# A change to a kernel

A Trainium2 kernel in Tile. Each change is traced through the code before it is run; then its result is given, and at the end why.

## The inputs

The reference program's inputs, by name, type and shape:

~~~text
x: float32 [1, 128, 256]
ctx_768: float32 [1, 12544, 192]
L0_xattn_Wq: float32 [256, 256]
L0_xattn_bq: float32 [256]
L0_xattn_Wk: float32 [192, 256]
L0_xattn_bk: float32 [256]
L0_xattn_Wv: float32 [192, 256]
L0_xattn_bv: float32 [256]
L0_xattn_W1: float32 [256, 512]
L0_xattn_b1: float32 [512]
L0_xattn_W2: float32 [512, 256]
L0_xattn_b2: float32 [256]
L0_attn_c_attn_w: float32 [256, 768]
L0_attn_c_attn_b: float32 [768]
L0_attn_c_proj_w: float32 [256, 256]
L0_attn_c_proj_b: float32 [256]
L0_ffn_Wg: float32 [256, 8]
L0_ffn_bg: float32 [8]
L0_ffn_W1: float32 [8, 256, 1024]
L0_ffn_b1: float32 [8, 1024]
L0_ffn_W2: float32 [8, 1024, 256]
L0_ffn_b2: float32 [8, 256]
L1_xattn_Wq: float32 [256, 1024]
L1_xattn_Wk: float32 [192, 1024]
L1_xattn_Wv: float32 [192, 1024]
L1_xattn_Wo: float32 [1024, 256]
L1_xattn_bo: float32 [256]
L1_attn_W: float32 [256, 256]
L1_ffn_router_kernel_DE: float32 [256, 8]
L1_ffn_kernel_gating_EDF: float32 [8, 256, 512]
L1_ffn_kernel_up_EDF: float32 [8, 256, 512]
L1_ffn_kernel_down_EFD: float32 [8, 512, 256]
~~~

## The kernel

This version passes the check below. Parts that the changes do not touch are left out, as marked.

~~~python
from contextlib import ExitStack, contextmanager
import concourse.bass as bass
import concourse.tile as tile
from concourse import mybir
from concourse.masks import make_identity
from concourse._compat import with_exitstack
F32 = mybir.dt.float32
AF = mybir.ActivationFunctionType
ALU = mybir.AluOpType
AX = mybir.AxisListType
P = 128
D = 256
C = 192
SK = 12544
NH = 16
NE = 8
KB = 512
SB = 1024
RING = 28
EPS = 1e-5
ROW_BV, ROW_XB2, ROW_AV, ROW_PROJ, ROW_BO, ROW_BG = 0, 256, 512, 768, 1024, 1280
ROWS = 1288
COL_BQ, COL_BK, COL_XB1, COL_AQK, COL_B1 = 0, 2, 4, 8, 12
COLS = 76
@with_exitstack
def perceiver(ctx: ExitStack, tc: tile.TileContext, a: dict, out: bass.AP):
    nc = tc.nc
    const = ctx.enter_context(tc.tile_pool(name="const", bufs=1))
    ring = ctx.enter_context(tc.tile_pool(name="ring", bufs=RING))
    xp = ctx.enter_context(tc.tile_pool(name="xp", bufs=2))
    small = ctx.enter_context(tc.tile_pool(name="small", bufs=4))
    banks = {}
    @contextmanager
    def psum_pool(name, w):
        with tc.tile_pool(name=name, bufs=2, space=bass.MemoryType.PSUM) as pool:
            banks["pool"], banks["w"] = pool, w
            yield pool
    def ps_s(name):
        return banks["pool"].tile([P, 2, KB], F32, tag="s", name=name)
    def ps_w(name):
        return banks["pool"].tile([P, KB], F32, tag="w", name=name, bufs=banks["w"])
    def slot(name):
        return ring.tile([P, 2 * KB], F32, tag="p", name=name)
    def slot_weight(name, ap):
        k, n = ap.shape
        t = slot(name)[:, : (k // P) * n].rearrange("p (c n) -> p c n", n=n)
        nc.sync.dma_start(t, ap.rearrange("(c p) n -> p c n", p=P))
        return t
    ps_wide, ps_t, ps_mm = ps_s, ps_w, ps_w
    def weight(pool, name, ap, tag=None):
        k, n = ap.shape
        t = pool.tile([P, k // P, n], F32, tag=tag or name, name=name)
        nc.sync.dma_start(t, ap.rearrange("(c p) n -> p c n", p=P))
        return t
    def context_weight(pool, name, ap):
        n = ap.shape[1]
        lo = pool.tile([P, n], F32, tag=name + "_lo", name=name + "_lo")
        hi = pool.tile([P, n], F32, tag=name + "_hi", name=name + "_hi")
        nc.sync.dma_start(lo, ap[0:P, :])
        nc.sync.dma_start(hi[0:64, :], ap[P:C, :])
        nc.sync.dma_start(hi[64:P, :], ap[P:C, :])
        return lo, hi
    ident = const.tile([P, P], F32, name="ident")
    make_identity(nc, ident)
    ones = const.tile([P, P], F32, name="ones")
    nc.gpsimd.memset(ones, 1.0)
    headmask = const.tile([P, 8], F32, name="headmask")
# ... lines 68 to 76 left out
    parity = const.tile([P, 2], F32, name="parity")
# ... lines 78 to 81 left out
    causal = const.tile([P, P], F32, name="causal")
# ... lines 83 to 87 left out
    rank = const.tile([P, NE], F32, name="rank")
    for e in range(NE):
        nc.gpsimd.memset(rank[:, e : e + 1], float(NE - e))
    eps = const.tile([P, 1], F32, name="eps")
    nc.gpsimd.memset(eps, EPS)
    rows = const.tile([1, ROWS], F32, name="rows")
    cols = const.tile([P, COLS], F32, name="cols")
    def add_row(ps, off, n, start=False, rows=rows):
        nc.tensor.matmul(ps, ones[0:1, :], rows[0:1, off : off + n], start=start, stop=True)
    def layernorm(x, name, bank=None):
        stats = small.tile([P, nc.vector.BN_STATS_DIM], F32, tag="bnst", name=name + "_st")
        nc.vector.bn_stats(stats, x)
        mv = small.tile([P, nc.vector.BN_AGGR_DIM], F32, tag="bnmv", name=name + "_mv")
        nc.vector.bn_aggr(mv, stats)
        std = small.tile([P, 1], F32, tag="std", name=name + "_std")
        nc.scalar.activation(std, mv[:, 1:2], AF.Sqrt, bias=eps)
        rstd = small.tile([P, 1], F32, tag="rstd", name=name + "_rstd")
        nc.vector.reciprocal(rstd, std)
        xn = xp.tile([P, D], F32, tag="xn", name=name)
        nc.vector.tensor_scalar(xn, x, mv[:, 0:1], rstd, ALU.subtract, ALU.mult)
        return xn, transposed(xp, xn, 2, name + "T", tag="xnT", bank=bank)
    def transposed(pool, t, n, name, tag, bank=None, **kw):
        tT = pool.tile([P, n, P], F32, tag=tag, name=name, **kw)
        for g in range(0, n, 4):
            m = min(4, n - g)
            pt = ps_t(f"{name}_ps{g}") if bank is None else bank
            for i in range(m):
                nc.tensor.transpose(pt[:, i * P : (i + 1) * P], t[:, (g + i) * P : (g + i + 1) * P], ident)
            nc.vector.tensor_copy(tT[:, g : g + m, :].rearrange("p c n -> p (c n)"), pt[:, : m * P])
        return tT
    def residual(x, ps, name):
        y = xp.tile([P, D], F32, tag="x", name=name)
        nc.vector.tensor_tensor(y, ps, x, ALU.add)
        return y
    def block_diagonal(pool, qT, chunk, qbd):
        nc.vector.tensor_tensor(
            qbd[:, 8 * chunk : 8 * chunk + 8, :],
            qT.unsqueeze(1).to_broadcast([P, 8, P]),
            headmask.unsqueeze(2).to_broadcast([P, 8, P]),
            ALU.mult,
        )
    def normalised(pool, acc, hd, name):
        rden = small.tile([P, NH], F32, tag="rden", name=name + "_rden")
        nc.vector.reciprocal(rden, acc[:, :, hd])
        o = pool.tile([P, NH, hd], F32, tag="o", name=name)
        nc.vector.tensor_tensor(
            o, acc[:, :, 0:hd], rden.unsqueeze(2).to_broadcast([P, NH, hd]), ALU.mult
        )
        return o.rearrange("p h d -> p (h d)")
    NS = (SK + SB - 1) // SB
    def load_context(pool, name, s, bufs, queue=None):
# ... lines 139 to 141 left out
        lo = pool.tile([P, SB], F32, tag="ctx_lo", name=name + "_lo", bufs=bufs)
        hi = pool.tile([P, SB // 2], F32, tag="ctx_hi", name=name + "_hi", bufs=bufs)
        queue = queue or nc.sync
        queue.dma_start(lo[:, :n], a["ctxT"][0:P, k0 : k0 + n])
        for r in range(2):
            queue.dma_start(
                hi[64 * r : 64 * r + 64, :h], a["ctxT"][P:C, k0 + r * h : k0 + (r + 1) * h]
            )
        return lo, hi, h
    def project_keys(name, wk, cx, j, bank=None):
        lo, hi, h = cx
        ps = [(bank or ps_w)(f"{name}_{r}") for r in range(2)]
        js = slice(j * P, (j + 1) * P)
        def tiled():
            for r in range(2):
                rs = slice(64 * r, 64 * r + 64)
                nc.tensor.matmul(ps[r][:, :h], wk[1][rs, js], hi[rs, :h], start=True, stop=False)
        def whole(r):
            nc.tensor.matmul(ps[r][:, :h], wk[0][:, js], lo[:, r * h : (r + 1) * h], start=False, stop=True)
        return ps, tiled, whole
    def project_values(name, wv, cx, j, bank=None):
        lo, hi, h = cx
        ps = [(bank or ps_w)(f"{name}_{r}") for r in range(2)]
        js = slice(j * P, (j + 1) * P)
        def tiled():
            for kc in range(h // P):
                ks = slice(kc * P, (kc + 1) * P)
                for r in range(2):
                    rs = slice(64 * r, 64 * r + 64)
                    nc.tensor.matmul(
                        ps[r][:, ks], hi[rs, ks], wv[1][rs, js], start=(kc == 0), stop=False,
                        skip_group_check=True,
                    )
        def whole(r):
            for kc in range(h // P):
                nc.tensor.matmul(
                    ps[r][:, kc * P : (kc + 1) * P], lo[:, r * h + kc * P : r * h + (kc + 1) * P],
                    wv[0][:, js], start=False, stop=True, skip_group_check=True,
                )
        return ps, tiled, whole
    def turned(pt, src):
        m = src.shape[1]
        for i in range(m):
            nc.tensor.transpose(pt[:, i * P : (i + 1) * P], src[:, i, :], ident)
        return pt[:, : m * P].rearrange("p (m q) -> p m q", q=P)
    def spread_column(dst, col):
        nc.tensor.transpose(dst, col.to_broadcast([P, P]), ident)
    def evacuated(i, dst, src):
        if i:
            nc.scalar.copy(dst, src)
        else:
            nc.vector.tensor_copy(dst, src)
    def router(logits, name):
        nmax = small.tile([P, 1], F32, tag="r_nmax", name=name + "_nmax")
        nc.vector.tensor_reduce(nmax, logits, AX.X, ALU.max, negate=True)
        pr = small.tile([P, NE], F32, tag="r_e", name=name + "_e")
        nc.scalar.activation(pr, logits, AF.Exp, bias=nmax)
        tot = small.tile([P, 1], F32, tag="r_tot", name=name + "_tot")
        nc.vector.tensor_reduce(tot, pr, AX.X, ALU.add)
        rtot = small.tile([P, 1], F32, tag="r_rtot", name=name + "_rtot")
        nc.vector.reciprocal(rtot, tot)
        prob = small.tile([P, NE], F32, tag="r_p", name=name + "_p")
        nc.vector.tensor_scalar(prob, pr, rtot, None, ALU.mult)
        best = []
        for i in range(2):
            m = small.tile([P, 1], F32, tag=f"r_m{i}", name=f"{name}_m{i}")
            nc.vector.tensor_reduce(m, prob, AX.X, ALU.max)
            at = small.tile([P, NE], F32, tag=f"r_at{i}", name=f"{name}_at{i}")
            nc.vector.scalar_tensor_tensor(at, prob, m, rank, ALU.is_equal, ALU.mult)
            first = small.tile([P, 1], F32, tag=f"r_first{i}", name=f"{name}_first{i}")
            nc.vector.tensor_reduce(first, at, AX.X, ALU.max)
            oh = small.tile([P, NE], F32, tag=f"r_oh{i}", name=f"{name}_oh{i}")
            nc.vector.tensor_scalar(oh, at, first, None, ALU.is_equal)
            best.append((m, oh))
            if i == 0:
                rest = small.tile([P, NE], F32, tag="r_rest", name=name + "_rest")
                nc.vector.scalar_tensor_tensor(rest, oh, -2.0, prob, ALU.mult, ALU.add)
                prob = rest
        return best
    def combined(best, ws, scale, name):
        w = small.tile([P, NE], F32, tag="r_w", name=name + "_w")
        nc.vector.tensor_scalar(w, best[0][1], ws[0], None, ALU.mult)
        w2 = small.tile([P, NE], F32, tag="r_w2", name=name + "_w2")
        nc.vector.scalar_tensor_tensor(w2, best[1][1], ws[1], w, ALU.mult, ALU.add)
        w3 = small.tile([P, NE], F32, tag="r_w3", name=name + "_w3")
        nc.vector.tensor_scalar(w3, w2, scale, None, ALU.mult)
        return w3
    with tc.tile_pool(name="l0w", bufs=1) as lw:
        x = xp.tile([P, D], F32, tag="x", name="x0")
        nc.sync.dma_start(x, a["x"][0])
        xwk = context_weight(lw, "xwk", a["L0_xattn_Wk"])
        nc.sync.dma_start(cols, a["cols"])
        xwq = slot_weight("xwq", a["L0_xattn_Wq"])
        xwv = context_weight(lw, "xwv", a["L0_xattn_Wv"])
        with tc.tile_pool(name="l0x", bufs=1) as work, ExitStack() as ps0:
            pp = ps0.enter_context(psum_pool("ps0", 2))
            AHEAD, LAG = 4, 13
            NV = 5
            sbs = [(j, s) for j in range(2) for s in range(NS)]
            groups = [(m, g) for m, (j, s) in enumerate(sbs) for g in range(min(SB, SK - s * SB) // 256)]
            per_octet = len(groups) // 2
            first = [t % per_octet % 10 == 0 for t in range(len(groups))]
            last = [t + 1 == len(groups) or first[t + 1] for t in range(len(groups))]
            range_of, start_of = [], []
            for t in range(len(groups)):
                if first[t]:
                    start_of.append(t)
                range_of.append(len(start_of) - 1)
            last_of = [t for t in range(len(groups)) if last[t]]
            kTs, ps, mx, spreads, kept, os, deferred = {}, {}, {}, {}, {}, {}, {}
            vs = [work.tile([P, 8, 152], F32, name=f"x0_v{i}") for i in range(NV)]
            for v in vs:
                nc.gpsimd.memset(v[:, :, 0:136].rearrange("p k (h d) -> p k h d", d=17)[:, :, :, 16:17], 1.0)
                nc.gpsimd.memset(v[:, :, 136:152], 1.0)
            NR = len(start_of)
            accs = work.tile([P, NR, 8, 17], F32, name="x0_accs")
            negmax = work.tile([P, NR, 8], F32, name="x0_negmax")
            ctxs = {}
            qz = work.tile([P, 2, 2, P], F32, name="x0_qz")
            def queries(j, xnT, pq):
                for c in range(2):
                    nc.tensor.matmul(
                        pq[:, :P], xwq[:, c, j * P : (j + 1) * P], xnT[:, c, :], start=(c == 0), stop=(c == 1)
                    )
                qT = work.tile([P, P], F32, tag="qT", name=f"x0_qT{j}")
                nc.vector.tensor_scalar(
                    qT, pq[:, :P], cols[:, COL_BQ + j : COL_BQ + j + 1], 0.25, ALU.add, ALU.mult
                )
                for u in range(2):
                    nc.vector.tensor_scalar(qz[:, j, u, :], qT, parity[:, u : u + 1], None, ALU.mult)
            def bank_m(name):
                return pp.tile([P, KB], F32, tag="m", name=name, bufs=1)
            def bank_o(name):
                return pp.tile([P, KB], F32, tag="o", name=name, bufs=1)
            def spare(name):
                return bank_o(name) if name.endswith("_1") else bank_m(name)
            def behind(t):
                return ((1, 2), (3, 4), (5, 6), (7,))[t] if t < 4 else (t + AHEAD,)
            def pieces(t):
                if t >= len(groups):
                    return []
                m, g = groups[t]
                j, s = sbs[m]
                if g == 0:
                    ctxs[m] = load_context(work, f"x0_ctx{m}", s, 2, None if m else nc.scalar)
                    kTs[m] = work.tile([P, SB], F32, tag="kT", name=f"x0_kT{m}", bufs=3)
                lo, hi, h = ctxs[m]
                v = vs[m % NV]
                bias = cols[:, COL_BK + j : COL_BK + j + 1]
                work_of = {"k": ([], [], []), "v": ([], [], [])}
                filling = t < LAG - 1 + AHEAD
                def keys_out(r, src):
                    dst = kTs[m][:, r * h : (r + 1) * h]
                    if filling:
                        nc.scalar.activation(dst, src[:, :h], AF.Identity, bias=bias)
                    else:
                        nc.vector.tensor_scalar(dst, src[:, :h], bias, None, ALU.add)
                def values_out(r, src):
                    n = h // P
                    dst = v[:, r * n : (r + 1) * n, 0:136].rearrange("p k (h d) -> p k h d", d=17)[:, :, :, 0:16]
                    evacuated(filling, dst, src[:, :h].rearrange("p (k h d) -> p k h d", h=8, d=16))
                def first_half(kind, make, w, evacuate):
                    bank = spare if kind == "v" and m < 2 else None
                    unit = make(f"x0_{kind}{m}", w, ctxs[m], j, bank)
                    tiled, whole, out = work_of[kind]
                    tiled.append(unit[1])
                    whole.append(lambda: unit[2](0))
                    out.append(lambda: evacuate(0, unit[0][0]))
                    deferred[m, kind] = lambda: unit[2](1), lambda: evacuate(1, unit[0][1])
                def second_half(kind):
                    for part, f in zip(work_of[kind][1:], deferred.pop((m, kind))):
                        part.append(f)
                short = s == NS - 1
                if g == 0:
                    first_half("k", project_keys, xwk, keys_out)
                if g == 1 or short:
                    second_half("k")
                if g == 2 or short:
                    first_half("v", project_values, xwv, values_out)
                if g == 3 or short:
                    second_half("v")
                return [f for kind in "kv" for part in work_of[kind] for f in part]
            def scores(t):
                m, g = groups[t]
                st = [ps_s(f"x0_s{t}_{k}") for k in range(2)]
                for c in range(2):
                    ks = slice((2 * g + c) * P, (2 * g + c + 1) * P)
                    for i in range(4):
                        rs = slice(32 * i, 32 * i + 32)
                        nc.tensor.matmul(
                            st[i // 2][:, i % 2, 256 * c : 256 * c + 256], kTs[m][rs, ks],
                            qz[rs, sbs[m][0]].rearrange("p u q -> p (u q)"), start=True, stop=True,
                        )
                return st
            def keep(t, st):
                b = range_of[t]
                ps[t] = [slot(f"x0_p{t}_{k}") for k in range(2)]
                if t == start_of[b] + 1:
                    mx[b] = work.tile([P, 2, 2, KB], F32, tag="mx", name=f"x0_mx{b}")
                for k in range(2):
# ... lines 342 to 346 left out
                    if b:
                        nc.vector.tensor_tensor(m, st[1 - k], old, ALU.max)
                if b == 0 and not first[t]:
                    for k in range(2):
                        m = mx[b][:, k]
                        new, old = (ps[i][k].rearrange("p (a n) -> p a n", a=2) for i in (t, t - 1))
                        nc.vector.tensor_tensor(m, new, old if t == 1 else m, ALU.max)
            def fold(b):
                spreads[b] = work.tile([P, 4, 256], F32, tag="spread", name=f"x0_spread{b}", bufs=2)
                for k in (1, 0):
                    dst, m = spreads[b][:, 2 * k : 2 * k + 2], mx[b][:, k].rearrange("p a (c n) -> p a c n", c=2)
                    if last_of[b] - start_of[b] < 9:
                        nc.vector.tensor_reduce(dst, m.rearrange("p a c n -> p a n c"), AX.X, ALU.max)
                    else:
                        nc.vector.tensor_tensor(dst, m[:, :, 0], m[:, :, 1], ALU.max)
            def range_maximum(b):
                for k in (1, 0):
                    free = last_of[b] + 1 - LAG + 2 >= start_of[b] - 1
                    pt = bank_m(f"x0_mt{b}_1") if k and free else ps_w(f"x0_mt{b}_{k}")
                    for a in range(2):
                        for u in range(2):
                            n0 = (2 * a + u) * P
                            nc.tensor.transpose(pt[:, n0 : n0 + P], spreads[b][:, 2 * k + a, u * P : (u + 1) * P], ident)
                    nc.vector.tensor_reduce(
                        negmax[:, b].rearrange("p (u i) -> p i u", u=2)[:, 2 * k : 2 * k + 2],
                        pt.rearrange("p (a u q) -> p a u q", a=2, u=2), AX.X, ALU.max, negate=True,
                    )
            def range_spread(b):
                pbs = [x.rearrange("p (a n) -> p a n", a=2) for x in (ps_w(f"x0_mb{b}"), bank_m(f"x0_m{b}"))]
                kept[b] = pbs
                for k in range(2):
                    for i in range(2):
                        for u in range(2):
                            h = 4 * u + 2 * k + i
                            spread_column(pbs[k][:, i, u * P : (u + 1) * P], negmax[:, b, h : h + 1])
                return pbs
            def range_spread_out(b, pbs):
                for k in range(2):
                    n = 2 - k
                    nc.scalar.copy(spreads[b][:, 2 * k : 2 * k + n], pbs[k][:, :n])
            def shares(t):
                if range_of[t] == NR - 1:
                    return 1, 0
                return (2, 1) if t + LAG - 1 < len(groups) else (2, 0)
            def shift(engine, t, k, banks, by):
                if banks.stop > banks.start:
                    v = ps[t][k].rearrange("p (a c n) -> p a c n", a=2, c=2)[:, banks]
                    n = banks.stop - banks.start
                    engine.tensor_tensor(v, v, by[:, banks].unsqueeze(2).to_broadcast([P, n, 2, 256]), ALU.add)
            def shifted_gpsimd(t):
                for k in range(2):
                    shift(nc.gpsimd, t, k, slice(0, shares(t)[k]), spreads[range_of[t]][:, 2 * k :])
            def shifted_vector(t):
                for k in range(2):
                    shift(nc.vector, t, k, slice(shares(t)[k], 2), kept[range_of[t]][k])
            def exponent(t, k):
                nc.scalar.activation(ps[t][k], ps[t][k], AF.Exp)
            def attend(t):
                m, g = groups[t]
                b = range_of[t]
                if first[t]:
                    os[b] = bank_o(f"x0_o{b}")
                p = ps.pop(t)
                v = vs[m % NV]
                for c in range(2):
                    for u in range(2):
                        for i in range(4):
                            n0 = KB * (i % 2) + 256 * c + P * u
                            nc.tensor.matmul(
                                os[b][32 * i : 32 * i + 32, u * P : (u + 1) * P],
                                v[:, 2 * g + c, 17 * (2 * i + u) : 17 * (2 * i + u) + 32],
                                p[i // 2][:, n0 : n0 + P],
                                start=(first[t] and c == 0 and u == 0), stop=(last[t] and c == 1),
                                skip_group_check=True,
                            )
            def collected(b):
                oT = work.tile([P, 2, P], F32, tag="oT", name=f"x0_oT{b}", bufs=1)
                nc.vector.tensor_copy(oT.rearrange("p u q -> p (u q)"), os.pop(b)[:, 0:256])
                return oT
            def gather(b, oT):
                pt = turned(ps_w(f"x0_ot{b}"), oT)
                nc.vector.tensor_copy(
                    accs[:, b].rearrange("p (u i) d -> p u i d", u=2),
                    pt.rearrange("p u (i d) -> p u i d", i=4)[:, :, :, 0:17],
                )
            with tc.manual_schedule():
                for f in pieces(0):
                    f()
                early = ps_s("x0_early")
                _, xnT = layernorm(x, "ln0", early[:, 0])
                queries(0, xnT, early[:, 1])
                oTs = {}
                spread_at = {max(l + 2, l0 + LAG - 2): b for b, (l0, l) in enumerate(zip(start_of, last_of))}
                for t in range(len(groups) + LAG + 1):
                    e, o = t - LAG + 1, t - LAG
                    e = e if 0 <= e < len(groups) else None
                    o = o if 0 <= o < len(groups) else None
                    st = scores(t) if t < len(groups) else None
                    ended = range_of[t - 1] if 1 <= t < len(groups) + 1 and last[t - 1] else None
                    b = spread_at.get(t)
                    spread = range_spread(b) if b is not None else None
                    if e is not None:
                        shifted_gpsimd(e)
                        if first[e]:
# ... lines 451 to 453 left out
                    if spread:
                        range_spread_out(b, spread)
                    if e is not None:
                        for k in range(2):
                            exponent(e, k)
                    if ended is not None:
                        fold(ended)
                    if 0 <= t - LAG + 2 < len(groups) and not first[t - LAG + 2]:
                        shifted_vector(t - LAG + 2)
                    ahead = [f for n in behind(t) for f in pieces(n)]
                    same = False
                    if o is not None and ahead:
                        (m, g), (mo, go) = groups[t + AHEAD], groups[o]
                        short = sbs[m][1] == NS - 1
                        same = m % NV == mo % NV and (short or g == 3 or (g == 2 and go < 2))
                    for f in () if same else ahead:
                        f()
                    if o is not None:
                        attend(o)
                        if last[o]:
                            oTs[range_of[o]] = collected(range_of[o])
                    for f in ahead if same else ():
                        f()
                    if ended is not None:
                        range_maximum(ended)
                    if t == 5:
                        queries(1, xnT, bank_m("x0_pq1"))
                    elif t == 8:
                        nc.sync.dma_start(rows, a["rows"])
                    if t > LAG and last[t - LAG - 1]:
                        g = range_of[t - LAG - 1]
                        gather(g, oTs.pop(g))
            ps0.close()
            ctx.enter_context(psum_pool("ps1", 4))
            with tc.manual_schedule():
                xw1 = slot_weight("xw1", a["L0_xattn_W1"])
                xw2 = slot_weight("xw2", a["L0_xattn_W2"])
                pb = ps_mm("bvb_ps")
                add_row(pb[:, :D], ROW_BV, D, start=True)
                kw = slot("k0_wk_lo"), slot("k0_wk_hi")
                nc.sync.dma_start(kw[0], a["L1_xattn_Wk"][0:P, :])
# ... lines 495 to 497 left out
                def load_pair(n):
                    hi = slot(f"k0_hi{n}")
                    for s in range(n, min(n + 2, NS)):
                        k0, h = s * SB, min(SB, SK - s * SB) // 2
                        lo = slot(f"k0_lo{s}")
                        nc.sync.dma_start(lo[:, : 2 * h], a["ctxT"][0:P, k0 : k0 + 2 * h])
                        hs = hi[:, (s - n) * KB : (s - n) * KB + h]
                        for r in range(2):
                            nc.sync.dma_start(
                                hs[64 * r : 64 * r + 64, :], a["ctxT"][P:C, k0 + r * h : k0 + (r + 1) * h]
                            )
                        pairs[s] = lo, hs, h
                def first_keys():
                    out = None
                    for s in range(NS):
                        if out:
                            out()
                        h = pairs[s][2]
                        pk, tiled, whole = project_keys(f"k0_{s}", kw, pairs[s], 0)
                        firstk[s] = slot(f"k0_{s}")
                        tiled()
                        yield
                        whole(0)
                        yield
                        whole(1)
                        def out(s=s, h=h, pk=pk):
                            for r in range(2):
                                nc.scalar.copy(firstk[s][:, r * h : (r + 1) * h], pk[r][:, :h])
# ... lines 526 to 528 left out
                def fill(n):
                    for i in range(n):
                        next(steps, None)
# ... lines 532 to 540 left out
                allneg = small.tile([P, 2, 8], F32, tag="allneg", name="x0_allneg")
# ... lines 542 to 556 left out
                for j in range(2):
                    rden = small.tile([P, 8], F32, tag="rden", name=f"x0_rden{j}")
# ... lines 559 to 578 left out
                for f in range(4):
                    nc.vector.tensor_scalar(
                        hT[:, f, :], ph[:, f * P : (f + 1) * P], cols[:, COL_XB1 + f : COL_XB1 + f + 1], 0.0,
                        ALU.add, ALU.max,
                    )
                fill(1)
                py = ps_mm("x0_py")
                for f in range(4):
                    nc.tensor.matmul(py[:, :D], hT[:, f, :], xw2[:, f, :], start=(f == 0), stop=False)
                add_row(py[:, :D], ROW_XB2, D)
                x = residual(x, py[:, :D], "x1")
                fill(3)
                _, xnT = layernorm(x, "ln1")
        def expert_weights(e):
            return (
                [slot_weight(f"f0_w1_{e}_{c}", a["L0_ffn_W1"][e, c * P : (c + 1) * P]) for c in range(2)],
                [slot_weight(f"f0_w2_{e}_{c}", a["L0_ffn_W2"][e, c * 512 : (c + 1) * 512]) for c in range(2)],
            )
        experts = {}
        with tc.tile_pool(name="l0a", bufs=1) as work, tc.manual_schedule():
# ... lines 599 to 601 left out
            qbd = work.tile([P, NH, P], F32, tag="qbd", name="a0_qbd")
            kT = work.tile([P, 2, P], F32, name="a0_kT")
            for j in (0, 2, 1, 3):
# ... lines 605 to 610 left out
                if j < 2:
                    qT = work.tile([P, P], F32, tag="qT", name=f"a0_qT{j}", bufs=2)
# ... lines 613 to 617 left out
            for c in range(2):
                nc.tensor.matmul(pv[:, :D], xnT[:, c, :], caw[c][:, 0, 2 * D : 3 * D], start=(c == 0), stop=False)
            add_row(pv[:, :D], ROW_AV, D)
            v = work.tile([P, NH, 17], F32, name="a0_v")
            nc.gpsimd.memset(v[:, :, 16:17], 1.0)
            acc = work.tile([P, NH, 17], F32, name="a0_acc")
            ps = []
            for g in range(2):
                st = ps_wide(f"a0_s{g}").rearrange("p a (b n) -> p (a b) n", n=P)
                for e in range(8):
                    nc.tensor.matmul(st[:, e, :], qbd[:, 8 * g + e, :], kT[:, g, :], start=True, stop=True)
                sm = work.tile([P, 8, P], F32, tag="sm", name=f"a0_sm{g}", bufs=2)
                nc.vector.tensor_tensor(sm, st, causal.unsqueeze(1).to_broadcast([P, 8, P]), ALU.add)
                nmax = small.tile([P, 8], F32, tag="a_nmax", name=f"a0_nmax{g}")
                nc.vector.tensor_reduce(nmax, sm, AX.X, ALU.max, negate=True)
                p = work.tile([P, 8, P], F32, tag="ap", name=f"a0_p{g}", bufs=2)
                for e in range(8):
                    nc.scalar.activation(p[:, e], sm[:, e], AF.Exp, bias=nmax[:, e : e + 1])
                ps.append(p)
            nc.vector.tensor_copy(v[:, :, 0:16], pv[:, :D].rearrange("p (h d) -> p h d", d=16))
            fill(3)
            load_pair(8)
            for g in range(2):
# ... lines 641 to 645 left out
                for e in range(8):
                    nc.tensor.matmul(
                        av[:, e * 17 : (e + 1) * 17], pT[:, e, :], v[:, 8 * g + e, :], start=True, stop=True
                    )
                nc.vector.tensor_copy(
# ... lines 651 to 658 left out
            for c in range(2):
                nc.tensor.matmul(py[:, :D], oT[:, c, :], cpw[:, c, :], start=(c == 0), stop=False)
            add_row(py[:, :D], ROW_PROJ, D)
            x = residual(x, py[:, :D], "x2")
            fill(4)
    lw = ctx.enter_context(tc.tile_pool(name="l1w", bufs=1))
# ... lines 665 to 667 left out
    b2 = lw.tile([NE, D], F32, name="f0_b2")
    nc.sync.dma_start(b2, a["L0_ffn_b2"])
    with tc.tile_pool(name="l0f", bufs=2) as work, tc.manual_schedule():
# ... lines 671 to 674 left out
        for c in range(2):
            nc.tensor.matmul(pl[:, :NE], xnT[:, c, :], wg[:, c, :], start=(c == 0), stop=False)
        add_row(pl[:, :NE], ROW_BG, NE)
        def up(e):
            w1 = experts[e][0]
            st = ps_wide(f"f0_h{e}").rearrange("p a (b n) -> p (a b) n", n=P)
            for f in range(8):
                for c in range(2):
                    nc.tensor.matmul(
                        st[:, f, :], w1[c][:, 0, f * P : (f + 1) * P], xnT[:, c, :], start=(c == 0), stop=(c == 1)
                    )
            return st
        def between(e, st):
            hb = work.tile([P, 8, P], F32, tag="hb", name=f"f0_hb{e}")
            b1 = cols[:, COL_B1 + 8 * e : COL_B1 + 8 * e + 8]
            nc.vector.tensor_tensor(hb, st, b1.unsqueeze(2).to_broadcast([P, 8, P]), ALU.add)
            hT = work.tile([P, 8, P], F32, tag="hT", name=f"f0_hT{e}")
            nc.scalar.activation(hT, hb, AF.Gelu_apprx_tanh)
            return hT
        def down(e, hT):
            w2 = experts[e][1]
            py = ps_mm(f"f0_py{e}")
            for f in range(8):
                nc.tensor.matmul(py[:, :D], hT[:, f, :], w2[f // 4][:, f % 4, :], start=(f == 0), stop=(f == 7))
            return py
        st = up(0)
        best = router(pl[:, :NE], "f0")
        den = small.tile([P, 1], F32, tag="den", name="f0_den")
        nc.vector.tensor_scalar(den, best[0][0], best[1][0], 1e-6, ALU.add, ALU.add)
        rden = small.tile([P, 1], F32, tag="rden1", name="f0_rden")
# ... lines 705 to 707 left out
        for e in range(NE):
# ... lines 709 to 711 left out
            if e == 0:
                pt = ps_t("f0_weT_ps")
                nc.tensor.transpose(pt[0:NE, 0:P], we, ident)
                weT = lw.tile([NE, P], F32, name="f0_weT")
                nc.vector.tensor_copy(weT, pt[0:NE, 0:P])
            py = down(e, hT)
            if e == 0:
                pb = ps_mm("f0_pb")
                nc.tensor.matmul(pb[:, :D], weT, b2, start=True, stop=True)
                x = residual(x, pb[:, :D], "x3_b")
            if e + 3 < NE:
# ... lines 723 to 726 left out
            y = xp.tile([P, D], F32, tag="x", name=f"x3_{e}")
# ... lines 728 to 730 left out
    with tc.tile_pool(name="l1x", bufs=1) as work:
        ywk = context_weight(work, "ywk", a["L1_xattn_Wk"])
        ywv = context_weight(work, "ywv", a["L1_xattn_Wv"])
        PASSES, LAG = NH // 2, NS + 1
        periods = [(j, s) for j in range(PASSES) for s in range(NS)]
        NP = len(periods)
        ctxs, kTs, vs, ps, mx, sums, spreads, os = {}, {}, {}, {}, {}, {}, {}, {}
        folded, negm = {}, {}
        qT = work.tile([P, 8, P], F32, name="x1_qT")
# ... lines 740 to 744 left out
            def queries(j0, j1):
                pq = ps_mm(f"x1_pq{j0}")
                for j in range(j0, j1):
                    for c in range(2):
                        nc.tensor.matmul(
                            pq[:, (j - j0) * P : (j - j0 + 1) * P], ywq[c][:, 0, j * P : (j + 1) * P],
                            xnT[:, c, :], start=(c == 0), stop=(c == 1),
                        )
                nc.vector.tensor_scalar(
                    qT[:, j0:j1, :].rearrange("p j n -> p (j n)"), pq[:, : (j1 - j0) * P], 0.125, None, ALU.mult
                )
            queries(0, 1)
        oT = work.tile([P, 8, P], F32, name="x1_oT")
        def tiles_of(s):
            n = min(SB, SK - s * SB) // P
            return [(0, 4), (4, 4)] if n == 8 else [(0, n)]
        def context(t):
            ctxs[t] = load_context(work, f"x1_ctx{t}", (t + 1) % NS, 2)
        def keys(t):
            j, s = periods[t]
            kTs[t] = work.tile([P, SB], F32, tag="kT", name=f"x1_kT{t}", bufs=2)
            cx = ctxs[t - 1]
            h = cx[2]
            pk, tiled, whole = project_keys(f"x1_k{t}", ywk, cx, j)
            def out(r):
                dst = kTs[t][:, r * h : (r + 1) * h]
                if r:
                    nc.scalar.copy(dst, pk[r][:, :h])
                else:
                    nc.vector.tensor_copy(dst, pk[r][:, :h])
            return tiled, whole, out
        def values(t):
            j, s = periods[t]
            vs[t] = work.tile([P, 8, P], F32, tag="v", name=f"x1_v{t}", bufs=3)
            cx = ctxs[t + LAG - 2]
            n = cx[2] // P
            pv, tiled, whole = project_values(f"x1_v{t}", ywv, cx, j)
            def out(r):
                nc.scalar.copy(
                    vs[t][:, r * n : (r + 1) * n, :].rearrange("p k d -> p (k d)"), pv[r][:, : n * P]
                )
            return tiled, whole, out
        def scores(t):
            j, s = periods[t]
            sts = []
            for i, (c0, n) in enumerate(tiles_of(s)):
                st = ps_s(f"x1_s{t}_{i}")
                for c in range(n):
                    ks = slice((c0 + c) * P, (c0 + c + 1) * P)
                    for u in range(2):
                        rs = slice(64 * u, 64 * u + 64)
                        nc.tensor.matmul(
                            st[:, u, c * P : (c + 1) * P], kTs[t][rs, ks], qT[rs, j, :], start=True, stop=True
                        )
                sts.append(st[:, :, : n * P])
            return sts
        def scores_kept(p, n):
            return p.rearrange("p (a n) -> p a n", a=2)[:, :, : n * P]
        def keep(t, sts, between=None):
            j, s = periods[t]
            ps[t] = [slot(f"x1_p{t}_{i}") for i in range(len(sts))]
            if s == 0:
                mx[j] = work.tile([P, 2, KB], F32, tag="mx", name=f"x1_mx{j}")
            def copy(i):
                nc.scalar.copy(scores_kept(ps[t][i], sts[i].shape[2] // P), sts[i])
            def maximum(i):
                n = sts[i].shape[2] // P
                if s == 0 and i == 0:
                    return
                old = scores_kept(ps[t][0], 4) if s == 0 else mx[j][:, :, : n * P]
                nc.vector.tensor_tensor(mx[j][:, :, : n * P], sts[i], old, ALU.max)
            if j == 0:
                for i in range(len(sts)):
                    copy(i)
                for i in range(len(sts)):
                    if s or i:
                        n = sts[i].shape[2] // P
                        m = mx[j][:, :, : n * P]
                        old = scores_kept(ps[t][0], 4) if s == 0 else m
                        nc.vector.tensor_tensor(m, scores_kept(ps[t][i], n), old, ALU.max)
                return
            copy(0)
            if between is not None:
                between()
            if len(sts) == 2:
# ... lines 830 to 832 left out
        def fold(j):
            folded[j] = work.tile([P, 2, P], F32, tag="folded", name=f"x1_folded{j}")
            nc.vector.tensor_reduce(folded[j], mx[j].rearrange("p a (c q) -> p a q c", q=P), AX.X, ALU.max)
        def pass_maximum(j):
            pt = turned(ps_w(f"x1_mt{j}"), folded[j])
            negm[j] = small.tile([P, 2], F32, tag="negm", name=f"x1_negm{j}")
            nc.vector.tensor_reduce(negm[j], pt, AX.X, ALU.max, negate=True)
        def pass_spread(j):
            spreads[j] = work.tile([P, 2, P], F32, tag="spread", name=f"x1_spread{j}", bufs=2)
            pb = ps_w(f"x1_mb{j}")
            for u in range(2):
                spread_column(pb[:, u * P : (u + 1) * P], negm[j][:, u : u + 1])
            nc.scalar.copy(spreads[j].rearrange("p u q -> p (u q)"), pb[:, : 2 * P])
        def shifted(t):
            j, s = periods[t]
            for p, (c0, n) in zip(ps[t], tiles_of(s)):
                v = p.rearrange("p (a c q) -> p a c q", a=2, q=P)[:, :, :n, :]
                engine = nc.gpsimd if j < PASSES - 1 else nc.vector
                engine.tensor_tensor(
                    v, v, spreads[j].unsqueeze(2).to_broadcast([P, 2, n, P]), ALU.add
                )
        def exponents(t):
            j, s = periods[t]
            for p, (c0, n) in zip(ps[t], tiles_of(s)):
                v = scores_kept(p, n)
                nc.scalar.activation(v, v, AF.Exp)
        def attend(t):
            j, s = periods[t]
            o = ps_w(f"x1_o{t}")
            total = sum(n for c0, n in tiles_of(s))
            for p, (c0, n) in zip(ps[t], tiles_of(s)):
                for c in range(n):
                    for u in range(2):
                        us = slice(64 * u, 64 * u + 64)
                        n0 = KB * u + c * P
                        nc.tensor.matmul(
                            o[us, 0:P], vs[t][:, c0 + c, us], p[:, n0 : n0 + P], start=(c0 + c == 0),
                            stop=(c0 + c == total - 1), skip_group_check=True,
                        )
            return o
        def added(t, i):
# ... lines 874 to 878 left out
            if j == PASSES - 1:
                if s == 0 and i == 0:
                    sums[j] = work.tile([P, 2, KB], F32, tag="wide", name=f"x1_sums{t}")
# ... lines 882 to 887 left out
            part = work.tile([P, 2, P], F32, tag="part", name=f"x1_part{t}_{i}", bufs=3)
            nc.vector.tensor_reduce(part, v, AX.X, ALU.add)
            if s == 0 and i == 0:
                sums[j] = part
                return
            total = work.tile([P, 2, P], F32, tag="sums", name=f"x1_sums{t}_{i}", bufs=2)
            nc.gpsimd.tensor_tensor(total, sums[j], part, ALU.add)
            sums[j] = total
        def attended(t, o):
            j, s = periods[t]
            if s == 0:
                os[j] = work.tile([P, P], F32, tag="o", name=f"x1_oacc{j}", bufs=2)
                nc.vector.tensor_copy(os[j], o[:, 0:P])
            else:
                nc.vector.tensor_tensor(os[j], o[:, 0:P], os[j], ALU.add)
        def pass_end(j):
            pd = ps_w(f"x1_den{j}")
            n = sums[j].shape[2] // P
            for c in range(n):
                for u in range(2):
                    nc.tensor.matmul(
                        pd[64 * u : 64 * u + 64, 0:P], ones[:, 0:64], sums[j][:, u, c * P : (c + 1) * P],
                        start=(c == 0), stop=(c == n - 1), skip_group_check=True,
                    )
            nc.vector.reciprocal(pd[:, 0:P], pd[:, 0:P])
            nc.vector.tensor_tensor(oT[:, j, :], os[j], pd[:, 0:P], ALU.mult)
# ... lines 914 to 949 left out
                def evicted():
                    k[2](1)
                    for r in range(2):
                        v[2](r)
# ... lines 954 to 985 left out
        py = ps_mm("x1_py")
# ... lines 987 to 990 left out
    with tc.tile_pool(name="l1a", bufs=1) as work:
# ... lines 992 to 995 left out
        wsum = work.tile([P, D], F32, name="a1_wsum")
        nc.scalar.copy(wsum, pc[:, :D])
        ps = ps_mm("a1_ps")
        for c in range(2):
            nc.tensor.matmul(ps[:, :P], xnT[:, c, :], xnT[:, c, :], start=(c == 0), stop=(c == 1))
        nmax = small.tile([P, 1], F32, tag="s_nmax", name="a1_nmax")
        nc.vector.tensor_reduce(nmax, ps[:, :P], AX.X, ALU.max, negate=True)
        nb = small.tile([P, 1], F32, tag="s_nb", name="a1_nb")
        nc.vector.tensor_scalar(nb, nmax, 1.0 / 16.0, None, ALU.mult)
        ex = work.tile([P, P], F32, name="a1_e")
        nc.scalar.activation(ex, ps[:, :P], AF.Exp, bias=nb, scale=1.0 / 16.0)
        tot = small.tile([P, 1], F32, tag="s_tot", name="a1_tot")
        nc.vector.tensor_reduce(tot, ex, AX.X, ALU.add)
        rtot = small.tile([P, 1], F32, tag="s_rtot", name="a1_rtot")
        nc.vector.reciprocal(rtot, tot)
        pr = work.tile([P, P], F32, name="a1_p")
        nc.vector.tensor_scalar(pr, ex, rtot, None, ALU.mult)
        vac = work.tile([P, P], F32, name="a1_vac")
        nc.vector.scalar_tensor_tensor(vac, pr, 0.01, pr, ALU.is_lt, ALU.mult)
        vs = small.tile([P, 1], F32, tag="s_vs", name="a1_vs")
        nc.vector.tensor_reduce(vs, vac, AX.X, ALU.add)
        sp = work.tile([P, P], F32, name="a1_sp")
        nc.vector.tensor_tensor(sp, pr, vac, ALU.subtract)
        ss = small.tile([P, 1], F32, tag="s_ss", name="a1_ss")
        nc.vector.tensor_reduce(ss, sp, AX.X, ALU.add)
        ss1 = small.tile([P, 1], F32, tag="s_ss1", name="a1_ss1")
        nc.vector.tensor_scalar(ss1, ss, 1e-9, None, ALU.add)
        rs = small.tile([P, 1], F32, tag="s_rs", name="a1_rs")
        nc.vector.reciprocal(rs, ss1)
        spn = work.tile([P, P], F32, name="a1_spn")
# ... lines 1026 to 1030 left out
        vs1 = small.tile([P, 1], F32, tag="s_vs1", name="a1_vs1")
        nc.vector.tensor_scalar(vs1, vs, 0.01, None, ALU.mult)
        y = xp.tile([P, D], F32, tag="x", name="x5")
        nc.vector.scalar_tensor_tensor(y, wsum, vs1, x, ALU.mult, ALU.add)
        x = y
    with tc.tile_pool(name="l1f", bufs=2) as work:
# ... lines 1037 to 1041 left out
        dif = small.tile([P, 1], F32, tag="dif", name="f1_dif")
        nc.vector.tensor_tensor(dif, best[1][0], best[0][0], ALU.subtract)
        e2 = small.tile([P, 1], F32, tag="e2", name="f1_e2")
        nc.scalar.activation(e2, dif, AF.Exp)
        den = small.tile([P, 1], F32, tag="den", name="f1_den")
        nc.vector.tensor_scalar(den, e2, 1.0, None, ALU.add)
        rden = small.tile([P, 1], F32, tag="rden1", name="f1_rden")
        nc.vector.reciprocal(rden, den)
        we = combined(best, (1.0, e2), rden, "f1")
        for e in range(NE):
# ... lines 1052 to 1061 left out
            act = work.tile([P, 512], F32, tag="act", name=f"f1_act{e}")
            nc.scalar.activation(act, st[:, 0, :], AF.Silu)
            fuse = work.tile([P, 4, P], F32, tag="fuse", name=f"f1_fuse{e}")
# ... lines 1065 to 1068 left out
            y = xp.tile([P, D], F32, tag="x", name=f"x6_{e}")
# ... lines 1070 to 1072 left out
_AS_GIVEN = [
# ... lines 1074 to 1078 left out
def kernel(**inputs):
# ... lines 1080 to 1103 left out
    for name, v in lay.items():
        v = np.ascontiguousarray(v)
        arrays[f"in_{name}_dram"] = v
        aps[name] = nc.dram_tensor(
            f"in_{name}_dram", v.shape, mybir.dt.from_np(v.dtype), kind="ExternalInput"
        ).ap()
    out = nc.dram_tensor("out_0_dram", (1, P, D), F32, kind="ExternalOutput").ap()
# ... lines 1111 to 1115 left out
~~~

## The check

Each version is built for the chip and then run in the instruction-level simulator with its race detector on. The run must end, and the outputs must be finite and agree with the reference within bounds. A version can fail by a data race, a semaphore race, a deadlock, NaN or inf, wrong values, a read of memory that it has not written, or a refusal by the build. The simulator fills memory that was never written with NaN and refuses most reads of bytes that still belong to an earlier tile. Tile gives a tile its slot at its first write; tiles of one tag take their slots in the order in which the code first writes them, while other ready work may be reordered; a deadlock over slots is found when the kernel is built. The race detector takes semaphore waits and drains, with what follows from them, as order. Queue order serves between TensorE's matmuls and transposes, except in the row-tile case below; on another engine it does not order a compute instruction's write after an earlier compute instruction's read, whatever the distance. It also counts as data races, when nothing orders them, two engines on one PSUM bank and 32-partition quadrant, reads included; two matmuls from different row tiles of one tiling mode into one bank and quadrant; and two Pool instructions in which different Q7 cores both read or both write the same 16 partitions, the cores being counted from each operand's start partition. A wait on an engine's compute instruction covers its earlier compute instructions. Most reads of SBUF or PSUM bytes last written under another tensor's name are refused, padding included.

## Change 1, to the kernel above

~~~diff
--- before.py
+++ after.py
@@ -156,8 +156,13 @@
             for r in range(2):
                 rs = slice(64 * r, 64 * r + 64)
                 nc.tensor.matmul(ps[r][:, :h], wk[1][rs, js], hi[rs, :h], start=True, stop=False)
-        def whole(r):
-            nc.tensor.matmul(ps[r][:, :h], wk[0][:, js], lo[:, r * h : (r + 1) * h], start=False, stop=True)
+        def whole(r, parts=range(1), of=1):
+            for i in parts:
+                n = h // of
+                nc.tensor.matmul(
+                    ps[r][:, i * n : (i + 1) * n], wk[0][:, js], lo[:, r * h + i * n : r * h + (i + 1) * n],
+                    start=False, stop=True, skip_group_check=True,
+                )
         return ps, tiled, whole
     def project_values(name, wv, cx, j, bank=None):
         lo, hi, h = cx
@@ -172,8 +177,9 @@
                         ps[r][:, ks], hi[rs, ks], wv[1][rs, js], start=(kc == 0), stop=False,
                         skip_group_check=True,
                     )
-        def whole(r):
-            for kc in range(h // P):
+        def whole(r, parts=range(1), of=1):
+            n = h // P // of
+            for kc in range(parts.start * n, parts.stop * n):
                 nc.tensor.matmul(
                     ps[r][:, kc * P : (kc + 1) * P], lo[:, r * h + kc * P : r * h + (kc + 1) * P],
                     wv[0][:, js], start=False, stop=True, skip_group_check=True,
@@ -276,7 +282,7 @@
             def spare(name):
                 return bank_o(name) if name.endswith("_1") else bank_m(name)
             def behind(t):
-                return ((1, 2), (3, 4), (5, 6), (7,))[t] if t < 4 else (t + AHEAD,)
+                return ((2,), (3, 4), (5, 6), (7,))[t] if t < 4 else (t + AHEAD,)
             def pieces(t):
                 if t >= len(groups):
                     return []
@@ -288,7 +294,6 @@
                 lo, hi, h = ctxs[m]
                 v = vs[m % NV]
                 bias = cols[:, COL_BK + j : COL_BK + j + 1]
-                work_of = {"k": ([], [], []), "v": ([], [], [])}
                 filling = t < LAG - 1 + AHEAD
                 def keys_out(r, src):
                     dst = kTs[m][:, r * h : (r + 1) * h]
@@ -300,27 +305,31 @@
                     n = h // P
                     dst = v[:, r * n : (r + 1) * n, 0:136].rearrange("p k (h d) -> p k h d", d=17)[:, :, :, 0:16]
                     evacuated(filling, dst, src[:, :h].rearrange("p (k h d) -> p k h d", h=8, d=16))
-                def first_half(kind, make, w, evacuate):
-                    bank = spare if kind == "v" and m < 2 else None
-                    unit = make(f"x0_{kind}{m}", w, ctxs[m], j, bank)
-                    tiled, whole, out = work_of[kind]
-                    tiled.append(unit[1])
-                    whole.append(lambda: unit[2](0))
-                    out.append(lambda: evacuate(0, unit[0][0]))
-                    deferred[m, kind] = lambda: unit[2](1), lambda: evacuate(1, unit[0][1])
+                def unit(kind):
+                    if kind == "k":
+                        make, w, out = project_keys, xwk, keys_out
+                    else:
+                        make, w, out = project_values, xwv, values_out
+                    return make(f"x0_{kind}{m}", w, ctxs[m], j, spare if kind == "v" and m < 2 else None), out
+                def first_half(kind):
+                    (banks, tiled, whole), out = deferred[m, kind] = unit(kind)
+                    return [tiled, lambda: whole(0, range(0, 1), 2)]
                 def second_half(kind):
-                    for part, f in zip(work_of[kind][1:], deferred.pop((m, kind))):
-                        part.append(f)
-                short = s == NS - 1
-                if g == 0:
-                    first_half("k", project_keys, xwk, keys_out)
-                if g == 1 or short:
-                    second_half("k")
-                if g == 2 or short:
-                    first_half("v", project_values, xwv, values_out)
-                if g == 3 or short:
-                    second_half("v")
-                return [f for kind in "kv" for part in work_of[kind] for f in part]
+                    (banks, tiled, whole), out = deferred.pop((m, kind))
+                    return [
+                        lambda: whole(0, range(1, 2), 2), lambda: out(0, banks[0]),
+                        lambda: whole(1), lambda: out(1, banks[1]),
+                    ]
+                if s == NS - 1:
+                    both = [unit(kind) for kind in "kv"]
+                    return [
+                        f for (banks, tiled, whole), out in both for f in (
+                            tiled, lambda whole=whole: whole(0), lambda whole=whole: whole(1),
+                            lambda out=out, banks=banks: out(0, banks[0]),
+                            lambda out=out, banks=banks: out(1, banks[1]),
+                        )
+                    ]
+                return (first_half, second_half)[g % 2]("kv"[g // 2])
             def scores(t):
                 m, g = groups[t]
                 st = [ps_s(f"x0_s{t}_{k}") for k in range(2)]
@@ -430,10 +439,12 @@
                     pt.rearrange("p u (i d) -> p u i d", i=4)[:, :, :, 0:17],
                 )
             with tc.manual_schedule():
-                for f in pieces(0):
+                (tiled, lo0), (lo1, k_out, *left) = pieces(0), pieces(1)
+                for f in (tiled, lo0, lo1):
                     f()
                 early = ps_s("x0_early")
                 _, xnT = layernorm(x, "ln0", early[:, 0])
+                k_out()
                 queries(0, xnT, early[:, 1])
                 oTs = {}
                 spread_at = {max(l + 2, l0 + LAG - 2): b for b, (l0, l) in enumerate(zip(start_of, last_of))}
@@ -460,12 +471,12 @@
                         fold(ended)
                     if 0 <= t - LAG + 2 < len(groups) and not first[t - LAG + 2]:
                         shifted_vector(t - LAG + 2)
-                    ahead = [f for n in behind(t) for f in pieces(n)]
+                    ahead = left + [f for n in behind(t) for f in pieces(n)]
+                    left = []
                     same = False
                     if o is not None and ahead:
                         (m, g), (mo, go) = groups[t + AHEAD], groups[o]
-                        short = sbs[m][1] == NS - 1
-                        same = m % NV == mo % NV and (short or g == 3 or (g == 2 and go < 2))
+                        same = g % 2 == 0 or (m % NV == mo % NV and g == 3)
                     for f in () if same else ahead:
                         f()
                     if o is not None:
~~~

### Trace

1. The diff in order.
 - `project_keys.whole` gains `parts` and `of`, and writes column slices of `ps[r]` (one bank, tag "w" by default).
 - `project_values.whole` gains the same over `kc`.
 - `behind(0)` becomes `(2,)` in place of `(1, 2)`.
 - `work_of` goes. `first_half` returns `tiled` plus half of lo for r=0. `second_half` returns the other half, out 0, whole 1, out 1. The short superblock gets its own list. Touched: "w" banks, `kTs`, `vs`, `deferred`.
 - The prologue runs pieces(0) and the first of pieces(1), then layernorm, then `k_out`, with the remainder in `left`.
 - The step loop puts `left` first, and `same` becomes `g % 2 == 0 or (m % NV == mo % NV and g == 3)`.

2. Sizes. NS = 13. Superblocks 0 to 11 have n = 1024, h = 512 and 4 groups. Superblock 12 has n = 256, h = 128 and one group. An octet has 49 groups, 98 in all. PSUM in `ps0`: "s" takes 2 tiles of 2 banks, "w" 2 banks, "m" 1, "o" 1, which is 8 banks. No bank is left over.

3. Does splitting `whole` keep the sums? Keys: `tiled` writes `ps[r][:, :h]` with `start=True`, and the two lo parts write columns 0:256 and 256:512 with `start=False`. As the Trainium skill states, a matmul without the first flag adds where the written bit is set, and `tiled` set all 512 columns. Values: parts 0:1 of 2 give kc 0,1 and parts 1:2 give kc 2,3, whose bits were set by `tiled` (clear only at kc=0). The two row tiles go to different banks `ps[0]` and `ps[1]`. The later callers, `whole(0)`, `whole(1)` and `k[2](1)`, use the defaults and cover all of h. The sums hold.

4. Do the closures bind the right objects? `(banks, tiled, whole), out = deferred[m, kind] = unit(kind)` unpacks `((ps, tiled, whole), out)` and stores the same pair. `second_half` pops that key. Each call of `pieces` makes fresh locals, and the short list binds `whole`, `out` and `banks` by default arguments. For the short one, both units are made first, but k's two outs precede v's `tiled` in the list, so its "w" tiles are freed before v's first write. Binding is sound.

5. Prologue. `(tiled, lo0), (lo1, k_out, *left)` unpacks 2 and 4 items. `tiled`, lo0 and lo1 fill x0_k0_0; layernorm uses `early`, not "w"; `k_out` writes kT columns 0:512. Step 0 scores read columns 0:256 and step 1 256:512. `left` (whole 1, out 1) runs in step 0, ahead of scores(2), which reads 512:768. pieces(2) puts v of m=0 in banks m and o through `spare`. No kT byte is read before its write.

6. Does the new `same` protect the V tiles? Values are now written only at g == 3 or in the short list. Group t+4 and o = t-13 are 17 apart. Within an octet a g=3 group meets mo = m-4, go = 2, a different tile of 5. Across the octet, local 4a+3 of octet 1 meets local 4a+35 of octet 0: mo = a+8 against m = a+13, equal mod 5, go = 3, and `same` places the write after that last attend. Short group 48 meets o = 31 (m 7, go 3), and g = 0 makes `same` true. V is safe.

7. How long does a pair of "w" banks stay held? Before, the first half ended with whole 0 and out 0, so bank 0 was released in its own step and only bank 1 stayed over. Now the first half is `[tiled, whole(0, range(0, 1), 2)]`: `tiled` first-writes both banks, and neither is read until `second_half` in the next step's `ahead`. From an even g's pieces to the next step's pieces, both "w" slots are therefore taken, for every key unit and for every value unit with m >= 2 (m < 2 uses `spare`). The question is whether any other "w" tile is first-written in that window.

8. Other users of "w" in the loop: `range_spread` (`ps_w(f"x0_mb{b}")`, near the step's start), `range_maximum` (after `ahead`), and `gather` (end of step). Ranges start at 0, 10, 20, 30, 40, 49 and so on, and end at 9, 19, 29, 39, 48 and so on. `ended` is first set at t = 10, with range 0.

9. Step 10 by hand. `behind(10)` is (14,): groups[14] is m = 3, g = 2, so pieces(14) is `first_half("v")` with m = 3 and bank None, hence `ps_w` for x0_v3_0 and x0_v3_1. Step 9 ran pieces(13), the second half of k3, whose two outs free both "w" slots, so v3's `tiled` takes them. o = -3 is None, so `same` is False and `ahead` runs at once. Then `if ended is not None: range_maximum(ended)` follows. For k = 1, `free` is 9 + 1 - 13 + 2 = -1 >= -1, true, so bank m serves. For k = 0, `ps_w("x0_mt0_0")` is first-written by `nc.tensor.transpose`.

10. Who frees a slot for x0_mt0_0? A slot is released after all accessors of x0_v3_0 or x0_v3_1. Those include `whole(0, range(1, 2), 2)`, out 0, `whole(1)` and out 1, all issued by pieces(15) in step 11. Under `tc.manual_schedule()` the loop's order is the code's, and on TensorE the transposes into x0_mt0_0 precede those matmuls. The transposes wait for a slot, the slot waits for the evacuation, and the evacuation waits for matmuls queued behind the transposes. That is a cycle over slots. With the old half, x0_v3_0 was evacuated within step 10 and one slot was free.

11. Could the scheduler escape by running the second half earlier? Only if work in the block may pass the blocked transposes; the block is explicitly manually scheduled, and its hand-made order, with `free` and `spare` choosing banks, makes sense only in order. How strictly the builder keeps that order is not printed, and some doubt remains there.

12. Is step 10 the only case? `spread_at` for range 0 is max(11, 11) = 11, and `range_spread(0)` first-writes `ps_w("x0_mb0")` before pieces(15) in step 11, so it meets the same held pair. At t = 20, group 24 is m 6, g 0: a key first half, again ahead of `range_maximum`. At t = 30 and 40, groups 34 and 44 have g = 2 and 0. The conflict recurs.

13. Weighing. The arithmetic, closures, V order and prologue hold. Both "w" slots are kept across a step boundary while `range_maximum(0)` in step 10 needs one, and only later TensorE instructions can release them. No earlier fault was found, and values never come into question. The forecast is a slot deadlock, found as the kernel is built.

Verdict before the run: it deadlocks (chance of passing: 10 in 100).

### Result

The version deadlocked.

~~~text
DeadlockException: Deadlock detected!
Tile x0_ctx5_lo_719 (needed by I-721, InstDMACopy from kernel.py::145) is waiting for a slot of tag 'ctx_lo' of pool 'l0x' (bufs=2); all of that tag's slots are held by x0_ctx3_lo_419, x0_ctx4_lo_551.
Tile x0_mt0_0_486 (needed by I-487, InstMatmult from kernel.py::378) is waiting for a slot of tag 'w' of pool 'ps0' (bufs=2); all of that tag's slots are held by x0_v3_0_468, x0_v3_1_469.
If the tiles on a line above must be live at the same time, raise bufs= for their tag or give some of them another tag.
  line 1122, in kernel: with tile.TileContext(nc) as tc:
~~~

## Trying a fix

Steps 9, 10 and 12 found it: `x0_mt0_0` is the waiter, and `x0_v3_0` and `x0_v3_1` hold both slots of tag `w`. The `ctx_lo` line follows: `x0_ctx3_lo` still awaits v3's `whole(1)`. A repair must empty bank 0 before such windows.

~~~diff
--- before.py
+++ after.py
@@ -313,12 +313,17 @@
                     return make(f"x0_{kind}{m}", w, ctxs[m], j, spare if kind == "v" and m < 2 else None), out
                 def first_half(kind):
-                    (banks, tiled, whole), out = deferred[m, kind] = unit(kind)
-                    return [tiled, lambda: whole(0, range(0, 1), 2)]
-                def second_half(kind):
-                    (banks, tiled, whole), out = deferred.pop((m, kind))
-                    return [
+                    (banks, tiled, whole), out = unit(kind)
+                    steps = [
+                        tiled, lambda: whole(0, range(0, 1), 2),
                         lambda: whole(0, range(1, 2), 2), lambda: out(0, banks[0]),
                         lambda: whole(1), lambda: out(1, banks[1]),
                     ]
+                    n = t - AHEAD
+                    users = (last, n - 1), (last, n - LAG - 1), (first, n - LAG + 3)
+                    cut = 4 if any(i >= 0 and at[i] for at, i in users) else 2
+                    deferred[m, kind] = steps[cut:]
+                    return steps[:cut]
+                def second_half(kind):
+                    return deferred.pop((m, kind))
                 if s == NS - 1:
                     both = [unit(kind) for kind in "kv"]
~~~

Where `range_maximum`, `gather` or the next step's `range_spread` falls between the halves, the first half now ends with out 0, leaving one `w` slot free as before the change; elsewhere the new split stays. Pieces 0 and 1 still unpack as 2 and 4. An early value write at g == 2 follows `attend`, and reaches only key tiles 0 to 3, already read. A fault hidden by the deadlock is the main remaining risk. Chance of passing: 84 in 100.

The patched version stopped with an error in the simulator.

~~~text
RuntimeError: Attempt to read from psum tensor x0_k0_0_149 but that data is in the middle of an accumulation group. 
~~~

### A second try, on top of the first

The run shows that the slot deadlock is gone: the build finishes, and a fault that it hid appears. The message names `x0_k0_0`, bank 0 of the first key unit, read by `k_out()`. Key `tiled` opens a checked group over all 512 columns with `start=True, stop=False`. The change gave key `whole` the flag `skip_group_check=True` and two 256-column writes, so no checked matmul closes that group; likely that is why the read is refused. Value units set the flag on both parts, so no group there is left open that way. A repair must close key groups under the check. Bank 0 therefore gets one group for each half, opened by its own hi matmul and closed by its lo matmul, as `scores` does with groups in one bank. Skipping the check in `tiled` would only hide it.

~~~diff
--- before.py
+++ after.py
@@ -149,18 +149,22 @@
             )
         return lo, hi, h
-    def project_keys(name, wk, cx, j, bank=None):
+    def project_keys(name, wk, cx, j, bank=None, halves=1):
         lo, hi, h = cx
         ps = [(bank or ps_w)(f"{name}_{r}") for r in range(2)]
         js = slice(j * P, (j + 1) * P)
+        def high(r, c0, c1):
+            rs = slice(64 * r, 64 * r + 64)
+            nc.tensor.matmul(ps[r][:, c0:c1], wk[1][rs, js], hi[rs, c0:c1], start=True, stop=False)
         def tiled():
             for r in range(2):
-                rs = slice(64 * r, 64 * r + 64)
-                nc.tensor.matmul(ps[r][:, :h], wk[1][rs, js], hi[rs, :h], start=True, stop=False)
+                high(r, 0, h if r else h // halves)
         def whole(r, parts=range(1), of=1):
             for i in parts:
                 n = h // of
+                if i:
+                    high(r, i * n, (i + 1) * n)
                 nc.tensor.matmul(
                     ps[r][:, i * n : (i + 1) * n], wk[0][:, js], lo[:, r * h + i * n : r * h + (i + 1) * n],
-                    start=False, stop=True, skip_group_check=True,
+                    start=False, stop=True,
                 )
         return ps, tiled, whole
@@ -308,5 +312,6 @@
                 def unit(kind):
                     if kind == "k":
-                        make, w, out = project_keys, xwk, keys_out
+                        halves = 1 if s == NS - 1 else 2
+                        make, w, out = lambda *u: project_keys(*u, halves), xwk, keys_out
                     else:
                         make, w, out = project_values, xwv, values_out
~~~

Each key group now opens and closes over the same columns, under the check. Bank 0 holds columns 0:256 finished before columns 256:512 start; that start clears written bits but keeps data, and nothing adds to the first half again. Bank 1, the short superblock and the later callers keep one group of h columns. The cost is one more hi matmul in each split unit. The remaining risk is a race further into the run, which neither run has reached. Chance of passing: 86 in 100.

The patched version passed the check.

The run confirms both patches together, not either alone, and not on a chip. They cure the deadlock for the check, and every key group now closes under it. "A repair must empty bank 0 before such windows" is too strong: moving the other users out of the windows could also serve. "would only hide it" is false: step 3's sums held, so no wrong value would be hidden. "A repair must close key groups under the check" is too strong as well: skipping the check on both parts, as the value units do, could also serve. The second patch therefore mends no sum and answers only the simulator's group check. It changes the skip flag and the group bounds together, so the run does not tell which of the two mattered. Given up: the late out 0 in shared windows, and half of the hi pair's adjacency.

## Why change 1 failed

The deciding rule comes from the message and from Tile's slot rule: a tile waits at its first write for a slot whose holders are all released. Before the change the first half ended with `evacuate(0, ...)`, which kept one slot free.

The second rule is inferred from the simulator's refusal, which reports an open group but names no flag: a group opened under its check has to be closed under it before a read. Before the change, key `whole` closed it without the skip flag.

On a chip. The build stops while the instructions are being ordered, so no program exists and nothing reaches a chip.

The trace in hindsight. The forecast was right, and by the true cause. Steps 9 and 10 decided it; their group 14, `free` = -1 and step 11 recount correctly. Step 7 is false in "for every key unit and for every value unit with m >= 2": the short units, keys and values of m = 12 and m = 25, run both outs in the same step, and k of m = 0 has its bank 0 read by `k_out` in the prologue. Step 3 counted "`k[2](1)`" among callers of `whole`; the binding is left out, but `keys` returns `tiled, whole, out`, so index 2 is likely `out`. Step 3's sums stand, but it did not ask whether key `whole`, with its new skip flag, still closed the group that `tiled` opened; that fault lay behind the deadlock. Step 13 is false for the check where it says that the prologue holds: the refused read of `x0_k0_0` is `k_out()` in the prologue. The result settles step 11's doubt: the builder did not run the second half early. Step 12's later collisions were not reported, but recount, and the patched version covers them, `range_spread(0)` at step 11 included.

To carry over. When a change defers the last use of a tile, such as the read-out of a PSUM bank, list every other first write of that tag in the window and count slots at the steps where it falls, here range ends, spreads and gathers. When it splits a matmul or changes its skip flag, see that each accumulation group is opened and closed under the same check.
